# Rework of the node-degree stage into quad-row layout, with a new split of slot scaling between two engines and a new threshold for the overflow route

A Trainium2 kernel in raw Bass, reviewed for correctness before it was run.

## The reference

~~~python
import numpy as np
import jax
import jax.numpy as jnp
def _softmax(x, axis=-1):
    return jax.nn.softmax(x, axis=axis)
def _gelu(x):
    return jax.nn.gelu(x, approximate=True)
def _silu(x):
    return jax.nn.silu(x)
def _sigmoid(x):
    return jax.nn.sigmoid(x)
def _layernorm(x, axis=-1, eps=1e-05):
    m = jnp.mean(x, axis=axis, keepdims=True)
    v = jnp.var(x, axis=axis, keepdims=True)
    return (x - m) / jnp.sqrt(v + eps)
def _scatter_add(tgt, idx, src, axis=0):
    return tgt.at[idx].add(src)
def _segment_sum(src, seg, n):
    return jax.ops.segment_sum(src, seg, n)
kernel_name = 'mk_gnn_resnorm_d2_gnn_r32_f313f8'
def setup_inputs(seed: int=0):
    np.random.seed(seed)
    _w = jnp.asarray
    def _rec_inputs():
        import jax
        import jax.numpy as jnp
        _gk = jax.random.key(seed)
        x = -0.0001006 + 1 * jax.random.normal(jax.random.fold_in(_gk, 1), (50000, 96), jnp.float32)
        src = jax.random.randint(jax.random.fold_in(_gk, 2), (50000,), 0, 50000, jnp.int32)
        dst = jax.random.randint(jax.random.fold_in(_gk, 3), (50000,), 0, 50000, jnp.int32)
        _o = jnp.argsort(dst, stable=True)
        src = src[_o]
        dst = dst[_o]
        return (x, src, dst)
    x, src, dst = _rec_inputs()
    def _L0_gnn_setup():
        import jax, jax.numpy as jnp
        import numpy as np
        N_NODES = 50000
        N_EDGES = 25000
        D_MODEL = 96
        HEADS = 4
        key = jax.random.key(seed)
        ks = jax.random.split(key, 6)
        scale = 1.0 / np.sqrt(D_MODEL)
        return {'embeds': jax.random.normal(ks[0], (N_NODES, D_MODEL), dtype=jnp.float32), 'qW': jax.random.normal(ks[1], (D_MODEL, D_MODEL), dtype=jnp.float32) * scale, 'kW': jax.random.normal(ks[2], (D_MODEL, D_MODEL), dtype=jnp.float32) * scale, 'vW': jax.random.normal(ks[3], (D_MODEL, D_MODEL), dtype=jnp.float32) * scale, 'rows': jax.random.randint(ks[4], (N_EDGES,), 0, N_NODES, dtype=jnp.int32), 'cols': jax.random.randint(ks[5], (N_EDGES,), 0, N_NODES, dtype=jnp.int32)}
    _L0_gnn_all = _L0_gnn_setup()
    _L0_gnn_in = {k: v for k, v in _L0_gnn_all.items() if k in ('qW', 'kW', 'vW')}
    del _L0_gnn_all
    def _L1_gnn_setup():
        import jax, jax.numpy as jnp
        import numpy as np
        N_NODES = 50000
        def mish(y):
            return y * jnp.tanh(jax.nn.softplus(y))
        def gcn_conv(x, edge_index, W, b):
            n = x.shape[0]
            loop = jnp.arange(n, dtype=edge_index.dtype)
            src = jnp.concatenate([edge_index[0], loop])
            dst = jnp.concatenate([edge_index[1], loop])
            h = x @ W
            deg = jax.ops.segment_sum(jnp.ones_like(dst, dtype=h.dtype), dst, num_segments=n)
            dinv = jnp.where(deg > 0, jax.lax.rsqrt(deg), 0.0)
            norm = dinv[src] * dinv[dst]
            msg = h[src] * norm[:, None]
            agg = jax.ops.segment_sum(msg, dst, num_segments=n)
            return agg + b
        key = jax.random.key(seed)
        ks = jax.random.split(key, 5)
        d_in, d_out = (96, 96)
        x = jax.random.normal(ks[0], (N_NODES, d_in), dtype=jnp.float32)
        edge_index = jax.random.randint(ks[1], (2, 25000), 0, N_NODES, dtype=jnp.int64)
        W_gcn = jax.random.normal(ks[2], (d_in, d_out), dtype=jnp.float32) / np.sqrt(d_in)
        b_gcn = jnp.zeros((d_out,), dtype=jnp.float32)
        W_lin = jax.random.normal(ks[3], (d_in, d_out), dtype=jnp.float32) / np.sqrt(d_in)
        b_lin = jnp.zeros((d_out,), dtype=jnp.float32)
        return {'x': x, 'edge_index': edge_index, 'W_gcn': W_gcn, 'b_gcn': b_gcn, 'W_lin': W_lin, 'b_lin': b_lin}
    _L1_gnn_all = _L1_gnn_setup()
    _L1_gnn_in = {k: v for k, v in _L1_gnn_all.items() if k in ('W_gcn', 'b_gcn', 'W_lin', 'b_lin')}
    del _L1_gnn_all
    return {'x': x, 'src': src, 'dst': dst, 'L0_gnn_qW': _L0_gnn_in['qW'], 'L0_gnn_kW': _L0_gnn_in['kW'], 'L0_gnn_vW': _L0_gnn_in['vW'], 'L1_gnn_W_gcn': _L1_gnn_in['W_gcn'], 'L1_gnn_b_gcn': _L1_gnn_in['b_gcn'], 'L1_gnn_W_lin': _L1_gnn_in['W_lin'], 'L1_gnn_b_lin': _L1_gnn_in['b_lin']}
def reference(x, src, dst, L0_gnn_qW, L0_gnn_kW, L0_gnn_vW, L1_gnn_W_gcn, L1_gnn_b_gcn, L1_gnn_W_lin, L1_gnn_b_lin):
    import jax
    import jax.numpy as jnp
    def _L0_gnn_ref(embeds, qW, kW, vW, rows, cols):
        import jax, jax.numpy as jnp
        import numpy as np
        N_NODES = 50000
        N_EDGES = 25000
        D_MODEL = 96
        HEADS = 4
        nvar, d = embeds.shape
        dh = d // HEADS
        e = rows.shape[0]
        q = (embeds[rows] @ qW).reshape(e, HEADS, dh)
        k = (embeds[cols] @ kW).reshape(e, HEADS, dh)
        v = (embeds[cols] @ vW).reshape(e, HEADS, dh)
        scores = jnp.clip(jnp.einsum('ehd,ehd->eh', q, k), -10.0, 10.0)
        exp_s = jnp.exp(scores)
        norms = jax.ops.segment_sum(exp_s, rows, num_segments=nvar)[rows]
        w = exp_s / (norms + 1e-08)
        res = jax.ops.segment_sum(w[:, :, None] * v, rows, num_segments=nvar).reshape(nvar, d)
        return embeds + res
    def _L1_gnn_ref(x, edge_index, W_gcn, b_gcn, W_lin, b_lin):
        import jax, jax.numpy as jnp
        import numpy as np
        N_NODES = 50000
        def mish(y):
            return y * jnp.tanh(jax.nn.softplus(y))
        def gcn_conv(x, edge_index, W, b):
            n = x.shape[0]
            loop = jnp.arange(n, dtype=edge_index.dtype)
            src = jnp.concatenate([edge_index[0], loop])
            dst = jnp.concatenate([edge_index[1], loop])
            h = x @ W
            deg = jax.ops.segment_sum(jnp.ones_like(dst, dtype=h.dtype), dst, num_segments=n)
            dinv = jnp.where(deg > 0, jax.lax.rsqrt(deg), 0.0)
            norm = dinv[src] * dinv[dst]
            msg = h[src] * norm[:, None]
            agg = jax.ops.segment_sum(msg, dst, num_segments=n)
            return agg + b
        x_gcn = gcn_conv(x, edge_index, W_gcn, b_gcn)
        x_skip = x @ W_lin + b_lin
        return mish(x_gcn + x_skip)
    edge_index = jnp.stack([src, dst])
    x = _layernorm(x + _L0_gnn_ref(x, L0_gnn_qW, L0_gnn_kW, L0_gnn_vW, src, dst), axis=-1)
    x = _layernorm(x + _L1_gnn_ref(x, edge_index, L1_gnn_W_gcn, L1_gnn_b_gcn, L1_gnn_W_lin, L1_gnn_b_lin), axis=-1)
    return x
_drawn_inputs = setup_inputs
def setup_inputs(seed=0):
    import zlib
    import numpy as np
    out = dict(_drawn_inputs(seed))
    spreads = {'L1_gnn_b_gcn': (0.0, 0.1), 'L1_gnn_b_lin': (0.0, 0.1)}
    factors = {}
    for name, (base, spread) in spreads.items():
        noise = np.random.default_rng([zlib.crc32(name.encode()), seed]).standard_normal(out[name].shape)
        drawn = base * np.exp(spread * noise) if base else spread * noise
        out[name] = jnp.asarray(drawn.astype(out[name].dtype))
    for name, factor in factors.items():
        out[name] = (out[name] * factor).astype(out[name].dtype)
    return out
~~~

## The kernel before

This version passed the check below.

Parts that the change does not touch are left out, as marked.

~~~python
import concourse.bass as bass
from concourse import mybir
from contextlib import ExitStack
F32 = mybir.dt.float32
F16 = mybir.dt.float16
I32 = mybir.dt.int32
ALU = mybir.AluOpType
ACT = mybir.ActivationFunctionType
AX = mybir.AxisListType.X
P = 128
QUAD = 4
EPS_LN = 1e-5
EPS_NORM = 1e-8
LIMIT = 10.0
ROUND = 1.5 * 2 ** 23
ACT_SET = "natural_log_exp_and_others"
class Shared:
    pass
class Steps:
    def __init__(self, eng, sem, per, i):
        self.eng, self.sem, self.per, self.i, self.k = eng, sem, per, i, 0
    def done(self, ins):
# ... lines 23 to 62 left out
def slots_by_block(nc, e, tag, key, other):
    ET, NB, NPB = e.ET, e.NB, e.NPB
    OV = NB
    HI, LO = 32, 16
    CH = 4
    LK = 14
    with ExitStack() as c:
        def sb(name, shape, dt=F32):
            return c.enter_context(nc.sbuf_tensor(tag + name, shape, dt))
        def sem(name):
            return c.enter_context(nc.semaphore(tag + name))
# ... lines 74 to 83 left out
        with ExitStack() as c1:
            hot = c1.enter_context(nc.sbuf_tensor(tag + "hot", [P, ET, 64], F16))
            hotT = c1.enter_context(nc.sbuf_tensor(tag + "hotT", [P, ET // 2, P], F16))
            hist = c1.enter_context(nc.sbuf_tensor(tag + "hist", [HI, ET, LO], F32))
            seen = c1.enter_context(nc.sbuf_tensor(tag + "seen", [P, ET + 2, LO], F16))
            turned = c1.enter_context(nc.sbuf_tensor(tag + "turned", [P, 4, CH // 2, P], F16))
            near = c1.enter_context(nc.sbuf_tensor(tag + "near", [P, 4, CH, P], F16))
            prod = c1.enter_context(nc.sbuf_tensor(tag + "prod", [P, 2, LK, LO], F32))
            s_seen0 = sem("s_seen_zeroed")
            with nc.Block() as block:
                @block.gpsimd
                def _(pool):
                    pool.memset(seen[:, :, :], 0.0).then_inc(s_seen0, 1)
                    pool.memset(hot[:, :, 48:64], 0.0).then_inc(s_seen0, 1)
                    pool.wait_ge(s_seen0, 2)
                @block.vector
# ... lines 100 to 120 left out
            with ExitStack() as c2:
                def bank(name, dt=F32):
                    return c2.enter_context(nc.psum_tensor(tag + name, [P, 2048 // (4 if dt == F32 else 2)], dt))
# ... lines 124 to 134 left out
                NC = ET // CH
# ... lines 136 to 168 left out
                def _(act):
# ... lines 170 to 176 left out
                    def keep(u, s, h):
                        after(act, s_Tc, u)
                        act.activation(hotT[:, bass.ds(u * (CH // 2), CH // 2), :], turned[:, s, :, :], ACT.Copy).then_inc(s_kept, 1)
                    chunks(act, [(0, keep), (1, near_)])
                @block.vector
                def _(dve):
# ... lines 183 to 191 left out
                    def reduce(u, s, h):
                        after(dve, s_near, u)
                        dve.tensor_reduce(rank[:, bass.ds(u * CH, CH)], near[:, s, :, :], AX, ALU.add).then_inc(s_red, 1)
                    chunks(dve, [(0, copies), (2, reduce)])
            s_scan = sem("s_scanned")
# ... lines 197 to 212 left out
            with ExitStack() as c2:
                pL = [c2.enter_context(nc.psum_tensor(f"{tag}pL{i}", [P, 512], F32)) for i in range(2)]
# ... lines 215 to 231 left out
                def _(dve):
                    def pick(u, s, h):
                        after(dve, s_look, u)
                        after(dve, s_base, u, 2)
                        dve.tensor_tensor(prod[:, s, :, :], pL[s][:, 0:LK * LO].rearrange("p (a b) -> p a b", b=LO),
                                          hot[:, bass.ds(u * LK, LK), HI:HI + LO], ALU.mult).then_inc(s_pick, 1)
                    def add(u, s, h):
                        after(dve, s_pick, u)
                        dve.tensor_reduce(base[:, bass.ds(u * LK, LK)], prod[:, s, :, :], AX, ALU.add).then_inc(s_base, 1)
                    pipeline(dve, ET // LK, 2, [(0, pick), (1, add)])
        with ExitStack() as c1:
            pA = c1.enter_context(nc.psum_tensor(tag + "pA", [P, 512], F32))
            pB = c1.enter_context(nc.psum_tensor(tag + "pB", [P, 512], F32))
            s_pre = sem("s_pre")
            block = c1.enter_context(nc.Block())
            FOUND = e.steps_done + 4
            @block.tensor
            def _(pe):
                pe.wait_ge(e.steps, FOUND)
                pe.matmul(pA[:, 0:ET], e.earlier16[:, :], ov16[:, :], start=True, stop=True)
                pe.matmul(pB[:, 0:ET], e.ones16[:, :], ov16[:, :], start=True, stop=True).then_inc(s_pre, 1)
            @block.vector
            def _(dve):
                ch = Chain(dve, e)
                ch.done(dve.tensor_tensor(rank[:, :], rank[:, :], base[:, :], ALU.add))
                ch.done(dve.tensor_scalar(t1[:, :], rank[:, :], float(P), None, ALU.is_ge))
                ch.done(dve.scalar_tensor_tensor(t1[:, :], b[:, :], float(NB), t1[:, :], ALU.is_lt, ALU.mult))
                ch.done(dve.tensor_copy(ov16[:, :], t1[:, :]))
                assert ch.k == FOUND
                ch.done(dve.tensor_tensor(ovb16[:, :], t1[:, :], b[:, :], ALU.mult))
                dve.wait_ge(s_pre, 1)
                ch.done(dve.tensor_tensor_scan(t2[:, :], e.ones[:, 0:1].to_broadcast([P, ET]), pB[:, 0:ET], 0.0, ALU.mult, ALU.add))
                ch.done(dve.tensor_copy(e.over[:, e.over_at:e.over_at + 1], t2[:, ET - 1:ET]))
                ch.done(dve.tensor_tensor(t2[:, :], t2[:, :], pB[:, 0:ET], ALU.subtract))
                ch.done(dve.tensor_tensor(t2[:, :], t2[:, :], pA[:, 0:ET], ALU.add))
                ch.done(dve.tensor_tensor(t2[:, :], t2[:, :], rank[:, :], ALU.subtract))
                ch.done(dve.tensor_tensor(t2[:, :], t2[:, :], t1[:, :], ALU.mult))
                ch.done(dve.tensor_tensor(rank[:, :], rank[:, :], t2[:, :], ALU.add))
                ch.done(dve.tensor_scalar(t2[:, :], b[:, :], -1.0, float(OV), ALU.mult, ALU.add))
                ch.done(dve.tensor_tensor(t2[:, :], t2[:, :], t1[:, :], ALU.mult))
                ch.done(dve.tensor_tensor(b[:, :], b[:, :], t2[:, :], ALU.add))
        with ExitStack() as c1:
            W = NB + 1
            BY_ACT = {0: (0, 1), 1: (0, 1), 2: (1,)}
            hot_b = c1.enter_context(nc.sbuf_tensor(tag + "hot_b", [P, 4, CH, W + 1], F16))
            hot_s = c1.enter_context(nc.sbuf_tensor(tag + "hot_s", [P, 4, CH, 2, P], F16))
            slot = c1.enter_context(nc.sbuf_tensor(tag + "slot", [P, 4, len(BY_ACT), P], F16))
            low = c1.enter_context(nc.sbuf_tensor(tag + "low", [P, W + 1], F32))
            value = c1.enter_context(nc.sbuf_tensor(tag + "value", [P, W + 1], F32))
            pTab = [c1.enter_context(nc.psum_tensor(f"{tag}pTab{i}", [P, 512], F32)) for i in range(2)]
            pOv = [c1.enter_context(nc.psum_tensor(f"{tag}pOv{i}", [P, 512], F32)) for i in range(2)]
            s_hot = sem("s_hot")
            s_slot = sem("s_slot")
            s_scaled = sem("s_scaled")
            s_tab = sem("s_tab")
            s_low = sem("s_low")
            NC = ET // CH
            block = c1.enter_context(nc.Block())
            @block.vector
            def _(dve):
                def hots(u, s, h):
                    after(dve, s_tab, u, 4)
                    t = bass.ds(u * CH, CH)
                    b_of, rank_of, vals_of = b[:, t], rank[:, t], (val_hi[:, t], val_lo[:, t])
                    for k in BY_ACT:
# ... lines 297 to 341 left out
            def _(act):
                def scaled(u, s, h):
                    after(act, s_slot, u)
                    after(act, s_tab, u, 4)
                    t = bass.ds(u * CH, CH)
                    vals_of = val_hi[:, t], val_lo[:, t]
                    for k, parts in BY_ACT.items():
                        for part in parts:
                            m = act.activation(hot_s[:, s, k, part, :], slot[:, s, k, :], ACT.Copy, scale=vals_of[part][:, k:k + 1])
                    m.then_inc(s_scaled, 1)
                pipeline(act, NC, 4, [(0, scaled)])
                act.wait_ge(s_tab, NC)
                act.activation(low[:, 0:W], pTab[1][:, 0:W], ACT.Copy).then_inc(s_low, 1)
                act.activation(low[:, W:W + 1], pOv[1][:, 0:1], ACT.Copy).then_inc(s_low, 1)
def degrees(nc, e, by_dst):
    NB, NPB, NQ = e.NB, e.NPB, e.NQ
    with ExitStack() as c:
        def sb(name, shape, dt=F32):
            return c.enter_context(nc.sbuf_tensor("deg_" + name, shape, dt))
        def sem(name):
            return c.enter_context(nc.semaphore("deg_" + name))
        hot = sb("hot", [P, 4, QUAD, NPB], F16)
        ov_lo = sb("ov_lo", [P, NPB], F16)
        ov_b = sb("ov_b", [P, NB], F16)
        log = sb("log", [NPB, NB])
        rows = sb("rows", [NQ, QUAD * NPB])
        pD = c.enter_context(nc.psum_tensor("deg_pD", [P, 512], F32))
        pR = c.enter_context(nc.psum_tensor("deg_pR", [P, 512], F32))
        s_ov = sem("s_ov_hot")
        s_hot = sem("s_hot")
        s_cnt = sem("s_counted")
        s_log = sem("s_log")
        s_turn = sem("s_turned")
        s_rows = sem("s_rows")
        s_out = sem("s_out")
        block = c.enter_context(nc.Block())
        @block.vector
        def _(dve):
            dve.tensor_scalar(ov_lo[:, :], e.iota16[:, 0:NPB], by_dst.lo[:, NB:NB + 1], None, ALU.is_equal).then_inc(s_ov, 1)
            dve.tensor_scalar(ov_b[:, :], e.iota16[:, 0:NB], by_dst.ov_b[:, 0:1], None, ALU.is_equal).then_inc(s_ov, 1)
            def hots(u, s, h):
                after(dve, s_cnt, u, 4)
                rows_in = by_dst.lo[:, bass.ds(u * QUAD, QUAD)]
                for j in range(QUAD):
                    m = dve.tensor_scalar(hot[:, s, j, :], e.iota16[:, 0:NPB], rows_in[:, j:j + 1], None, ALU.is_equal)
                m.then_inc(s_hot, 1)
            pipeline(dve, NQ, 4, [(0, hots)])
        @block.tensor
        def _(pe):
            pe.wait_ge(s_ov, 2)
            pe.matmul(pD[0:NPB, 0:NB], ov_lo[:, :], ov_b[:, :], start=True, stop=False, skip_group_check=True)
            def count(u, s, h):
                after(pe, s_hot, u)
                pe.sem_inc(e.carry, 1)
                counts = pD[0:NPB, bass.ds(u * QUAD, QUAD)]
                for j in range(QUAD):
                    m = pe.matmul(counts[:, j:j + 1], hot[:, s, j, :], e.ones16[:, 0:1], start=False, stop=True,
                                  skip_group_check=True)
                m.then_inc(s_cnt, 1)
            pipeline(pe, NQ, 4, [(0, count)])
            pe.wait_ge(s_log, 2)
            for j in range(QUAD):
                m = pe.transpose(pR[0:NQ, j * NPB:(j + 1) * NPB], e.dinv_b[:, j * NQ:(j + 1) * NQ], e.ident[0:NPB, 0:NPB])
            m.then_inc(s_turn, 1)
        @block.scalar
        def _(act):
            act.wait_ge(s_cnt, NQ)
            act.activation(log[:, :], pD[0:NPB, 0:NB], ACT.Ln, bias=e.ones[0:NPB, 0:1]).then_inc(s_log, 1)
            act.wait_ge(s_log, 1)
            act.activation(e.dinv_b[:, :], log[:, :], ACT.Exp, scale=-0.5).then_inc(s_log, 1)
            act.wait_ge(s_turn, 1)
            act.activation(rows[:, :], pR[0:NQ, 0:QUAD * NPB], ACT.Copy).then_inc(s_rows, 1)
            act.wait_ge(s_rows, 1)
            act.dma_start(e.dinv_rows.rearrange("(j b) p -> b j p", j=QUAD), rows[:, :].rearrange("b (j p) -> b j p", j=QUAD)).then_inc(s_out, 16)
            act.wait_ge(s_out, 16)
def attention(nc, e, by_src):
    N, D, H, DH, A, R1 = e.N, e.D, e.H, e.DH, e.A, e.R1
    NB, NPB, NQ = e.NB, e.NPB, e.NQ
    QN = QUAD * NPB
    LASTP = (N - (NQ - 1) * QN) // QUAD
    with ExitStack() as c:
        def sb(name, shape, dt=F32):
            return c.enter_context(nc.sbuf_tensor("a_" + name, shape, dt))
        def sem(name):
            h = c.enter_context(nc.semaphore("a_" + name))
            e.spare.append(h.num)
            return h
        bank = [c.enter_context(nc.psum_tensor(f"a_bank{i}", [P, 512], F32)) for i in range(8)]
        pHot, pDst, pSrc, pQ, pK, pAcc = bank[:6]
        pV = bank[6:8]
        ov_con = sb("ov_con", [P, A])
        with ExitStack() as c1:
            idx = c1.enter_context(nc.sbuf_tensor("ao_idx", [P, 2], I32))
            rows = c1.enter_context(nc.sbuf_tensor("ao_rows", [P, 2, D], F32))
            rowsT = c1.enter_context(nc.sbuf_tensor("ao_rowsT", [D, 2, P], F32))
            q_sb = c1.enter_context(nc.sbuf_tensor("ao_q", [P, D], F32))
            prod = c1.enter_context(nc.sbuf_tensor("ao_prod", [P, D], F32))
            score = c1.enter_context(nc.sbuf_tensor("ao_score", [P, H], F32))
# ... lines 440 to 463 left out
            def _(pool):
                with pool.If(e.fast(pool)):
                    pool.wait_ge(e.steps, done + 2)
                    for k in range(2):
                        pool.indirect_dma_start(rows[:, k, :], None, e.x[:, :],
# ... lines 469 to 471 left out
            def _(pe):
                with pe.If(e.fast(pe)):
                    pe.wait_ge(so_rows, 32)
                    pe.transpose(pHot[0:D, 0:P], rows[:, 0, :], e.ident[:, :])
                    pe.transpose(pHot[0:D, P:2 * P], rows[:, 1, :], e.ident[:, :]).then_inc(so_T, 1)
                    pe.wait_ge(so_Tc, 1)
                    pe.matmul(pQ[:, 0:D], rowsT[:, 0, :], e.q_w[:, :], start=True, stop=True)
# ... lines 479 to 481 left out
            def _(act):
                with act.If(e.fast(act)):
                    act.preload_act_table_set(ACT_SET)
                    act.wait_ge(so_T, 1)
                    act.activation(rowsT[:, :, :], pHot[0:D, 0:2 * P].rearrange("p (a b) -> p a b", a=2), ACT.Copy).then_inc(so_Tc, 1)
                    act.wait_ge(so_qkv, 1)
                    act.activation(q_sb[:, :], pQ[:, 0:D], ACT.Copy).then_inc(so_q, 1)
                    act.wait_ge(e.steps, done + 5)
                    act.activation(ov_con[:, D:A], score[:, :], ACT.Exp).then_inc(so_e, 1)
        RING = 6
        idx = [sb(f"idx{i}", [P, QUAD], I32) for i in range(RING)]
# ... lines 493 to 551 left out
        def _(act):
            def index(u, s, h):
                landed(act, d_rows, s, h, 16 * QUAD, 1)
                act.activation(idx[s][:, :], by_src.oth[:, bass.ds(u * QUAD, QUAD)], ACT.Copy).then_inc(s_idx, 1)
            def turned(u, s, h):
                after(act, s_hotT, u)
                after(act, s_srcT, u, 1)
                act.activation(hotT[:, :, :], pHot[0:NPB, :].rearrange("p (a b) -> p a b", a=QUAD), ACT.Copy).then_inc(s_hotTc, 1)
            def exps(u, s, h):
                after(act, s_clip, u)
                after(act, s_acc, u, 3)
                act.activation(con[s % 3][:, :, D:A], score[:, :].rearrange("p (j h) -> p j h", j=QUAD), ACT.Exp).then_inc(s_exp, 1)
            def turned2(u, s, h):
                after(act, s_dstT, u)
                after(act, s_kv, u, 1)
                act.activation(dstT[:, :, :], pDst[0:D, :].rearrange("p (a b) -> p a b", a=QUAD), ACT.Copy).then_inc(s_dstTc, 1)
            def turned3(u, s, h):
                after(act, s_srcT, u)
                after(act, s_q, u, 1)
                act.activation(srcT[:, :, :], pSrc[0:D, :].rearrange("p (a b) -> p a b", a=QUAD), ACT.Copy).then_inc(s_srcTc, 1)
            def queries(u, s, h):
                after(act, s_q, u)
                after(act, s_prod, u, 1)
                act.activation(q_sb[:, :, :], pQ[:, 0:QUAD * D].rearrange("p (a b) -> p a b", a=QUAD), ACT.Copy).then_inc(s_qc, 1)
            def rstd_(u, s, h):
                after(act, s_mv, u)
                after(act, s_rstd, u, 1)
                act.activation(lnv[:, :], mv[s % 2][:, :, 1], ACT.Ln, bias=e.eps[0:NPB, 0:1]).then_inc(s_lnv, 1)
                landed(act, d_out, s, h, 16, 1)
                act.activation(x1r[s][:, :, D], e.dinv_b[:, bass.ds(u * QUAD, QUAD)], ACT.Copy).then_inc(s_dcol, 1)
                after(act, s_lnv, u)
                after(act, s_x1, u, 2)
                act.activation(rstd[s % 2][:, :], lnv[:, :], ACT.Exp, scale=-0.5).then_inc(s_rstd, 1)
            def norm(u, s, h):
                after(act, s_shift, u)
# ... lines 587 to 596 left out
        def _(dve):
            def select(u, s, h):
                after(dve, s_acc, u, RING)
                dve.tensor_tensor(hot[s][:, :, :], e.iota[:, 0:NPB].unsqueeze(1).to_broadcast([P, QUAD, NPB]),
                                  by_src.lo[:, bass.ds(u * QUAD, QUAD)].unsqueeze(2).to_broadcast([P, QUAD, NPB]), ALU.is_equal).then_inc(s_hot, 1)
            def beyond(u, s, h):
                after(dve, s_acc, u, RING)
                dve.tensor_scalar(hot_ov[s][:, :, :], e.quad_rows[:, :, :], by_src.ov_row[:, bass.ds(u, 1)], None,
                                  ALU.is_equal).then_inc(s_hov, 1)
            def product(u, s, h):
                after(dve, s_qc, u)
# ... lines 608 to 615 left out
            def score_(u, s, h):
                after(dve, s_prod, u)
                after(dve, s_exp, u, 1)
                dve.tensor_reduce(score[:, :], prod[:, :, :].rearrange("p j (h d) -> p (j h) d", h=H), AX, ALU.add).then_inc(s_sc, 1)
            def recip(u, s, h):
                after(dve, s_den, u)
# ... lines 622 to 716 left out
def convolution(nc, e, by_dst):
    N, D, R1 = e.N, e.D, e.R1
    NB, NPB, NQ = e.NB, e.NPB, e.NQ
    QN = QUAD * NPB
    LASTP = (N - (NQ - 1) * QN) // QUAD
    with ExitStack() as c:
        def sb(name, shape, dt=F32):
            return c.enter_context(nc.sbuf_tensor("c_" + name, shape, dt))
        def sem(name):
            h = c.enter_context(nc.semaphore("c_" + name))
            e.spare.append(h.num)
            return h
        bank = [c.enter_context(nc.psum_tensor(f"c_bank{i}", [P, 512], F32)) for i in range(6)]
        pOwn, pSum, pY = bank[0], bank[1:3], bank[3:6]
        RING = 6
# ... lines 732 to 800 left out
        def _(act):
            def index(u, s, h):
                landed(act, d_rows, s, h, 16 * QUAD, 1)
                act.activation(idx[s][:, :], by_dst.oth[:, bass.ds(u * QUAD, QUAD)], ACT.Copy).then_inc(s_idx, 1)
            def logs(u, s, h):
                after(act, s_n, u)
                after(act, s_r, u, 1)
                act.activation(lg[:, :], n_[s % 2][:, :], ACT.Ln, bias=e.two[0:NPB, 0:1]).then_inc(s_lg, 1)
            def scale_own(u, s, h):
                landed(act, d_own, s, h, 32)
# ... lines 811 to 814 left out
            def recips(u, s, h):
                after(act, s_lg, u)
                after(act, s_t, u, 2)
                act.activation(r_[s % 2][:, :], lg[:, :], ACT.Exp, scale=-1.0).then_inc(s_r, 1)
            def turned(u, s, h):
                after(act, s_ownT, u)
                after(act, s_y, u, 3)
                act.activation(ownT[s % 3][:, :], pOwn[0:R1, 0:QN], ACT.Copy).then_inc(s_ownTc, 1)
            def capped(u, s, h):
                after(act, s_y, u)
                after(act, s_u, u, 1)
                act.activation(cap[:, :], pY[s % 3][0:NPB, 0:QUAD * D], ACT.Relu, bias=e.twenty[0:NPB, 0:1], scale=-1.0).then_inc(s_cap, 1)
                after(act, s_cap, u)
                after(act, s_n, u, 2)
                act.activation(u_[s % 2][:, :], cap[:, :], ACT.Exp, bias=e.twenty[0:NPB, 0:1], scale=-1.0).then_inc(s_u, 1)
            def rstd_(u, s, h):
                after(act, s_mv, u)
                after(act, s_rstd, u, 1)
                act.activation(lnv[:, :], mv[s % 2][:, :, 1], ACT.Ln, bias=e.eps[0:NPB, 0:1]).then_inc(s_lnv, 1)
                after(act, s_lnv, u)
                after(act, s_res, u, 2)
# ... lines 836 to 949 left out
def general(nc, e):
    N, D, H, DH, A, ET, NT, LASTN, DUMP, ROWS = e.N, e.D, e.H, e.DH, e.A, e.ET, e.NT, e.LASTN, e.DUMP, e.ROWS
    src_i, dst_i, src_f, dst_f, ident, below, dump, ones = e.src_i, e.dst_i, e.src_f, e.dst_f, e.ident, e.below, e.dump, e.ones
    with ExitStack() as ctx:
        def sem(name):
            return ctx.enter_context(nc.semaphore("g_" + name, num=e.spare.pop()))
        dinv = ctx.enter_context(nc.sbuf_tensor("g_dinv", [P, NT], F32))
        with ExitStack() as c1:
            zero = c1.enter_context(nc.sbuf_tensor("g_zero", [P, 25 * A], F32))
# ... lines 959 to 978 left out
        with ExitStack() as c2:
            hi_i = c2.enter_context(nc.sbuf_tensor("hi_i", [P, ET], I32))
            lo_i = c2.enter_context(nc.sbuf_tensor("lo_i", [P, ET], I32))
            hi_f = c2.enter_context(nc.sbuf_tensor("hi_f", [P, ET], F32))
            lo_f = c2.enter_context(nc.sbuf_tensor("lo_f", [P, ET], F32))
            cols_i = c2.enter_context(nc.sbuf_tensor("cols_i", [P, NT], I32))
            cols = c2.enter_context(nc.sbuf_tensor("cols", [P, NT], F16))
            hot_hi = c2.enter_context(nc.sbuf_tensor("hot_hi", [P, 2, NT], F16))
            hot_lo = c2.enter_context(nc.sbuf_tensor("hot_lo", [P, 2, P], F16))
            logdeg = c2.enter_context(nc.sbuf_tensor("logdeg", [P, NT], F32))
            deg = c2.enter_context(nc.psum_tensor("deg", [P, NT], F32))
# ... lines 990 to 1032 left out
            def _(act):
                with act.If(e.slow(act)):
# ... lines 1035 to 1038 left out
                    act.activation(dinv[:, :], logdeg[:, :], ACT.Exp, scale=-0.5).then_inc(s_log, 1)
                    act.wait_ge(s_log, 2)
        with ExitStack() as c3:
            def tsb(name, shape, dt=F32):
                return c3.enter_context(nc.sbuf_tensor(name, shape, dt))
            def bank(name):
                return c3.enter_context(nc.psum_tensor(name, [P, 512], F32))
# ... lines 1046 to 1066 left out
            for layer in range(2):
                W = A if layer == 0 else D
                table = e.sums0 if layer == 0 else e.sums1
                key_all = src_f if layer == 0 else dst_f
                with ExitStack() as c4:
                    L = f"l{layer}_"
# ... lines 1073 to 1087 left out
                    DVE_STEPS = 13 if layer == 0 else 8
# ... lines 1089 to 1124 left out
                    def _(pool):
                        with pool.If(e.slow(pool)):
                            with pool.Fori(0, ET) as i:
                                pool.wait_ge(s_st, i * 3 + 3)
                                pool.sem_inc(s_carry, 1)
                                if layer == 0:
                                    pool.indirect_dma_start(rows[:, 0, :], None, e.x[:, :],
                                                            bass.IndirectOffsetOnAxis(ap=gs[:, 0:1], axis=0)).then_inc(s_rows, 16)
                                    pool.indirect_dma_start(rows[:, 1, :], None, e.x[:, :],
                                                            bass.IndirectOffsetOnAxis(ap=gd[:, 0:1], axis=0)).then_inc(s_rows, 16)
                                else:
                                    pool.indirect_dma_start(rows[:, 0, :], None, e.x1s_plain[:, :],
                                                            bass.IndirectOffsetOnAxis(ap=gs[:, 0:1], axis=0)).then_inc(s_rows, 16)
                                pool.wait_ge(s_totc, i + 1)
                                pool.sem_inc(s_carry, 1)
# ... lines 1140 to 1143 left out
                    def _(pe):
                        with pe.If(e.slow(pe)):
                            with pe.Fori(0, ET) as i:
                                pe.wait_ge(s_st, i * 3 + 3)
                                t = pe.transpose(pkey[:, :], key[:, 0:1].to_broadcast([P, P]), ident[:, :])
                                if layer == 0:
                                    pe.wait_ge(s_rows, i * 32 + 32)
                                    pe.sem_inc(s_carry, 1)
                                    pe.transpose(pT[0:D, 0, :], rows[:, 0, :], ident[:, :])
# ... lines 1153 to 1160 left out
                                if layer == 1:
                                    pe.wait_ge(s_rows, i * 16 + 16)
                                pe.sem_inc(s_carry, 1)
                                pe.matmul(ptot[:, 0:W], same[:, :], contrib[:, 0:W] if layer == 0 else rows[:, 0, :],
                                          start=True, stop=True).then_inc(s_tot, 1)
                    if layer == 0:
                        @block.scalar
                        def _(act):
                            with act.If(e.slow(act)):
                                act.preload_act_table_set(ACT_SET)
                                with act.Fori(0, ET) as i:
                                    act.wait_ge(s_T, i + 1)
                                    act.activation(rowsT[:, :, :], pT[0:D, 0:2, :], ACT.Copy).then_inc(s_Tc, 1)
                                    act.wait_ge(s_qkv, i + 1)
                                    act.activation(q_sb[:, :], pq[:, :], ACT.Copy).then_inc(s_q, 1)
                                    act.wait_ge(s_sc, i + 1)
                                    act.activation(contrib[:, D:A], score[:, :], ACT.Exp).then_inc(s_e, 1)
                if layer == 0:
                    dense(nc, e, dinv, 0)
        dense(nc, e, dinv, 1)
def dense(nc, e, dinv, layer):
    N, D, H, DH, NT, A, LASTN = e.N, e.D, e.H, e.DH, e.NT, e.A, e.LASTN
    ident, ones, eps, bias2 = e.ident, e.ones, e.eps, e.bias2
    with ExitStack() as c:
        L = f"d{layer}_"
        def tsb(name, shape, dt=F32):
            return c.enter_context(nc.sbuf_tensor(L + name, shape, dt))
        def sem(name):
            return c.enter_context(nc.semaphore(L + name, num=e.spare.pop()))
# ... lines 1190 to 1204 left out
        pT = c.enter_context(nc.psum_tensor(L + "pT", [P, 512], F32))[0:D, 0:2 * P].rearrange("p (a b) -> p a b", a=2)
        py = c.enter_context(nc.psum_tensor(L + "py", [P, 512], F32))[:, 0:D]
# ... lines 1207 to 1223 left out
        INS = 2 if layer == 0 else 3
        OUTS = 2 if layer == 0 else 1
        DVE_STEPS = 9 if layer == 0 else 12
# ... lines 1227 to 1231 left out
        def _(sp):
            with sp.If(e.slow(sp)):
                def body(i, n):
                    at = bass.ds(i * P, n)
                    sp.wait_ge(s_out, i * OUTS * 16)
                    if layer == 0:
                        sp.dma_start(xin[0:n, :], e.x[at, :]).then_inc(s_in, 16)
# ... lines 1239 to 1244 left out
                    if layer == 0:
                        sp.dma_start(e.x1_plain[at, :], y1[0:n, :]).then_inc(s_out, 16)
                        sp.dma_start(e.x1s_plain[at, :], y2[0:n, :]).then_inc(s_out, 16)
                    else:
                        sp.dma_start(e.out[at, :], y1[0:n, :]).then_inc(s_out, 16)
                loop(sp, body)
                sp.wait_ge(s_out, NT * OUTS * 16)
        @block.vector
        def _(dve):
# ... lines 1254 to 1290 left out
        if layer == 1:
            @block.tensor
            def _(pe):
                with pe.If(e.slow(pe)):
                    def body(i, n):
                        pe.wait_ge(s_agg, i + 1)
                        pe.sem_inc(s_carry, 1)
                        pe.transpose(pT[:, 0, 0:n], agg[0:n, :], ident[0:n, 0:n])
                        pe.transpose(pT[:, 1, 0:n], xin[0:n, :], ident[0:n, 0:n]).then_inc(s_T, 1)
                        pe.wait_ge(s_Tc, i + 1)
                        pe.sem_inc(s_carry, 1)
                        pe.matmul(py[0:n, :], rT[:, 0, 0:n], e.g_w[:, :], start=True, stop=False)
                        pe.matmul(py[0:n, :], rT[:, 1, 0:n], e.lin_w[0:D, :], start=False, stop=False)
                        pe.matmul(py[0:n, :], ones[0:2, 0:n], bias2[:, :], start=False, stop=True).then_inc(s_lin, 1)
                    loop(pe, body)
        @block.scalar
        def _(act):
            with act.If(e.slow(act)):
                def body(i, n):
                    if layer == 1:
                        act.wait_ge(s_T, i + 1)
                        act.activation(rT[:, :, 0:n], pT[:, :, 0:n], ACT.Copy).then_inc(s_Tc, 1)
                        act.wait_ge(s_cap, i + 1)
                        act.activation(y2[0:n, :], h[0:n, :], ACT.Exp).then_inc(s_e, 1)
                    act.wait_ge(s_var, i + 1)
                    act.activation(lnv[0:n, :], mv[0:n, 1:2], ACT.Ln, bias=eps[0:n, :]).then_inc(s_act, 1)
                    act.wait_ge(s_act, i + 1)
                    act.activation(rstd[0:n, :], lnv[0:n, :], ACT.Exp, scale=-0.5).then_inc(s_rstd, 1)
                act.preload_act_table_set(ACT_SET)
                loop(act, body)
def gnn(nc, x, src, dst, qW, kW, vW, gW, gb, lW, lb, out):
    N, D = x.shape
    E = src.shape[0]
    H = 4
    NPB = 108
    NQ = -(-N // (QUAD * NPB))
    NB = NQ * QUAD
    ET = -(-E // P)
    ET += -ET % 28
    LASTE = E - (P - 1) * ET
    NT = -(-N // P)
    A = D + H
    R1 = D + 4
    DUMP = N
    ROWS = N + P + (-(N + P)) % P
    assert NB + 2 <= 512 and ET <= 512 and N < 2 ** 16 and NPB < P and NQ % 4 == 0
    assert (N - (NQ - 1) * QUAD * NPB) % QUAD == 0
    with ExitStack() as ctx:
        def sb(name, shape, dt=F32):
            return ctx.enter_context(nc.sbuf_tensor(name, shape, dt))
        def sem(name):
            return ctx.enter_context(nc.semaphore(name))
# ... lines 1343 to 1348 left out
        e.sums0 = nc.dram_tensor("sums0", (ROWS, A), F32).ap()
        e.sums1 = nc.dram_tensor("sums1", (ROWS, D), F32).ap()
        e.x1_plain = nc.dram_tensor("x1_plain", (N, D), F32).ap()
        e.x1s_plain = nc.dram_tensor("x1s_plain", (N, D), F32).ap()
        e.x1_rows = nc.dram_tensor("x1_rows", (N, R1), F32).ap()
        e.dinv_rows = nc.dram_tensor("dinv_rows", (NB, NPB), F32).ap()
# ... lines 1355 to 1387 left out
        with ExitStack() as c1:
            s_ld, s_w, s_pad, s_c, s_d, s_lin = [c1.enter_context(nc.semaphore(n)) for n in
                                                 ("s_edges", "s_weights", "s_pads_set", "s_pool_constants", "s_dve_constants", "s_lin")]
            ints = c1.enter_context(nc.sbuf_tensor("ints", [P, 512], I32))
            ints_q = c1.enter_context(nc.sbuf_tensor("ints_q", [P, QUAD, NPB], I32))
            ints_s = c1.enter_context(nc.sbuf_tensor("ints_s", [P, NQ], I32))
            ints_d = c1.enter_context(nc.sbuf_tensor("ints_d", [P, 1], I32))
# ... lines 1395 to 1430 left out
            def _(dve):
# ... lines 1432 to 1438 left out
                dve.tensor_copy(e.iota[:, :], ints[:, 0:P]).then_inc(s_d, 1)
                dve.tensor_copy(e.iota16[:, :], ints[:, 0:NB + 2]).then_inc(s_d, 1)
                dve.tensor_copy(e.quad_rows[:, :, :], ints_q[:, :, :]).then_inc(s_d, 1)
                dve.tensor_copy(e.quad_start[:, :], ints_s[:, :]).then_inc(s_d, 1)
                dve.wait_ge(s_ld, 16 * 4)
                dve.tensor_copy(e.src_f[:, :], e.src_i[:, :]).then_inc(s_pad, 1)
                dve.tensor_copy(e.dst_f[:, :], e.dst_i[:, :]).then_inc(s_pad, 1)
                dve.wait_ge(s_pad, 4)
                dve.tensor_scalar_min(e.src_i[:, :], e.src_f[:, :], float(N - 1)).then_inc(s_pad, 1)
                dve.tensor_scalar_min(e.dst_i[:, :], e.dst_f[:, :], float(N - 1)).then_inc(s_pad, 1)
                dve.wait_ge(s_pad, 6)
                dve.wait_ge(s_d, 11)
        for k, (t, key, other) in enumerate((("src", e.src_f, e.dst_f), ("dst", e.dst_f, e.src_f))):
            v = tables[k]
            e.oth, e.lo, e.ov_b, e.ov_key, e.ov_row, e.over_at = v.oth, v.lo, v.ov_b, v.ov_key, v.ov_row, k
            slots_by_block(nc, e, t + "_", key[:, :], other[:, :])
        with ExitStack() as c1:
            block = c1.enter_context(nc.Block())
            @block.vector
            def _(dve):
                ch = Chain(dve, e)
                ch.done(dve.tensor_tensor(e.over[:, 0:1], e.over[:, 0:1], e.over[:, 1:2], ALU.max))
                ch.done(dve.tensor_scalar(e.flag[:, :], e.over[:, 0:1], -1.0, None, ALU.is_gt))
        degrees(nc, e, tables[1])
        attention(nc, e, tables[0])
        convolution(nc, e, tables[1])
        general(nc, e)
def kernel(**inputs):
    import numpy as np
    import concourse.bacc as bacc
    from concourse.bass_utils import run_bass_kernel_spmd
    nc = bacc.Bacc("TRN2", target_bir_lowering=False, num_devices=1)
    names = ("x", "src", "dst", "L0_gnn_qW", "L0_gnn_kW", "L0_gnn_vW",
             "L1_gnn_W_gcn", "L1_gnn_b_gcn", "L1_gnn_W_lin", "L1_gnn_b_lin")
    arrays, aps = {}, []
    for n in names:
        a = np.ascontiguousarray(inputs[n])
        arrays["in_" + n] = a
        aps.append(nc.dram_tensor("in_" + n, a.shape, mybir.dt.from_np(a.dtype), kind="ExternalInput").ap())
    out = nc.dram_tensor("out", inputs["x"].shape, F32, kind="ExternalOutput").ap()
    gnn(nc, *aps, out)
    r = run_bass_kernel_spmd(nc, [arrays], core_ids=[0])
    return r.results[0]["out"]
~~~

## The change

The degree stage now counts a whole quad of blocks with one wide matmul, in place of four one-column matmuls. A sliding window over a band with a single column of ones routes the counts of quad u to row u of PSUM. The inverse square roots therefore come out in the layout `dinv_rows` wants and can be stored at once, while four transposes produce `dinv_b`. The slot tables give ScalarE one more scaled one-hot per chunk, and the general route is chosen only when more than 128 edges overflow their blocks.

~~~diff
--- before.py
+++ after.py
@@ -271,9 +271,9 @@
                 ch.done(dve.tensor_tensor(t2[:, :], t2[:, :], t1[:, :], ALU.mult))
                 ch.done(dve.tensor_tensor(b[:, :], b[:, :], t2[:, :], ALU.add))
         with ExitStack() as c1:
             W = NB + 1
-            BY_ACT = {0: (0, 1), 1: (0, 1), 2: (1,)}
+            BY_ACT = {0: (0, 1), 1: (0, 1), 2: (0, 1)}
             hot_b = c1.enter_context(nc.sbuf_tensor(tag + "hot_b", [P, 4, CH, W + 1], F16))
             hot_s = c1.enter_context(nc.sbuf_tensor(tag + "hot_s", [P, 4, CH, 2, P], F16))
             slot = c1.enter_context(nc.sbuf_tensor(tag + "slot", [P, 4, len(BY_ACT), P], F16))
             low = c1.enter_context(nc.sbuf_tensor(tag + "low", [P, W + 1], F32))
@@ -359,27 +359,39 @@
         def sb(name, shape, dt=F32):
             return c.enter_context(nc.sbuf_tensor("deg_" + name, shape, dt))
         def sem(name):
             return c.enter_context(nc.semaphore("deg_" + name))
+        QN = QUAD * NPB
         hot = sb("hot", [P, 4, QUAD, NPB], F16)
-        ov_lo = sb("ov_lo", [P, NPB], F16)
-        ov_b = sb("ov_b", [P, NB], F16)
-        log = sb("log", [NPB, NB])
-        rows = sb("rows", [NQ, QUAD * NPB])
+        band = sb("band", [P, 2 * NQ], F16)
+        inside = sb("inside", [P, NQ])
+        ov_quad = sb("ov_quad", [P, NQ], F16)
+        ov_in = sb("ov_in", [P, NQ])
+        ov_at = sb("ov_at", [P, 1])
+        ov_hot = sb("ov_hot", [P, QN], F16)
+        log = sb("log", [NQ, QN])
+        rows = sb("rows", [NQ, QN])
         pD = c.enter_context(nc.psum_tensor("deg_pD", [P, 512], F32))
         pR = c.enter_context(nc.psum_tensor("deg_pR", [P, 512], F32))
-        s_ov = sem("s_ov_hot")
+        done = e.steps_done
         s_hot = sem("s_hot")
         s_cnt = sem("s_counted")
         s_log = sem("s_log")
         s_turn = sem("s_turned")
-        s_rows = sem("s_rows")
         s_out = sem("s_out")
         block = c.enter_context(nc.Block())
         @block.vector
         def _(dve):
-            dve.tensor_scalar(ov_lo[:, :], e.iota16[:, 0:NPB], by_dst.lo[:, NB:NB + 1], None, ALU.is_equal).then_inc(s_ov, 1)
-            dve.tensor_scalar(ov_b[:, :], e.iota16[:, 0:NB], by_dst.ov_b[:, 0:1], None, ALU.is_equal).then_inc(s_ov, 1)
+            ch = Chain(dve, e)
+            ch.done(dve.memset(band[:, :], 0.0))
+            ch.done(dve.memset(band[:, NQ:NQ + 1], 1.0))
+            ch.done(dve.tensor_scalar(inside[:, :], by_dst.ov_row[:, :], float(QN), None, ALU.is_lt))
+            ch.done(dve.scalar_tensor_tensor(inside[:, :], by_dst.ov_row[:, :], 0.0, inside[:, :], ALU.is_ge, ALU.mult))
+            ch.done(dve.tensor_copy(ov_quad[:, :], inside[:, :]))
+            ch.done(dve.tensor_tensor(ov_in[:, :], inside[:, :], by_dst.ov_row[:, :], ALU.mult))
+            ch.done(dve.tensor_reduce(ov_at[:, :], ov_in[:, :], AX, ALU.add))
+            ch.done(dve.tensor_scalar(ov_hot[:, :], e.quad_rows[:, :, :].rearrange("p j n -> p (j n)"), ov_at[:, 0:1], None, ALU.is_equal))
+            assert ch.k == done + 8
             def hots(u, s, h):
                 after(dve, s_cnt, u, 4)
                 rows_in = by_dst.lo[:, bass.ds(u * QUAD, QUAD)]
                 for j in range(QUAD):
@@ -387,33 +399,33 @@
                 m.then_inc(s_hot, 1)
             pipeline(dve, NQ, 4, [(0, hots)])
         @block.tensor
         def _(pe):
-            pe.wait_ge(s_ov, 2)
-            pe.matmul(pD[0:NPB, 0:NB], ov_lo[:, :], ov_b[:, :], start=True, stop=False, skip_group_check=True)
+            pe.wait_ge(e.steps, done + 8)
+            pe.matmul(pD[0:NQ, 0:QN], ov_quad[:, :], ov_hot[:, :], start=True, stop=False, skip_group_check=True)
             def count(u, s, h):
                 after(pe, s_hot, u)
                 pe.sem_inc(e.carry, 1)
-                counts = pD[0:NPB, bass.ds(u * QUAD, QUAD)]
-                for j in range(QUAD):
-                    m = pe.matmul(counts[:, j:j + 1], hot[:, s, j, :], e.ones16[:, 0:1], start=False, stop=True,
-                                  skip_group_check=True)
-                m.then_inc(s_cnt, 1)
+                pe.matmul(pD[0:NQ, 0:QN], band[:, bass.ds(NQ - u, NQ)], hot[:, s, :, :].rearrange("p j n -> p (j n)"), start=False,
+                          stop=isinstance(u, int) and u == NQ - 1, skip_group_check=True).then_inc(s_cnt, 1)
             pipeline(pe, NQ, 4, [(0, count)])
             pe.wait_ge(s_log, 2)
             for j in range(QUAD):
-                m = pe.transpose(pR[0:NQ, j * NPB:(j + 1) * NPB], e.dinv_b[:, j * NQ:(j + 1) * NQ], e.ident[0:NPB, 0:NPB])
+                m = pe.transpose(pR[0:NPB, j * NQ:(j + 1) * NQ], rows[:, j * NPB:(j + 1) * NPB], e.ident[0:NQ, 0:NQ])
             m.then_inc(s_turn, 1)
         @block.scalar
         def _(act):
+            act.preload_act_table_set(ACT_SET)
             act.wait_ge(s_cnt, NQ)
-            act.activation(log[:, :], pD[0:NPB, 0:NB], ACT.Ln, bias=e.ones[0:NPB, 0:1]).then_inc(s_log, 1)
+            act.activation(log[:, :], pD[0:NQ, 0:QN], ACT.Ln, bias=e.ones[0:NQ, 0:1]).then_inc(s_log, 1)
             act.wait_ge(s_log, 1)
-            act.activation(e.dinv_b[:, :], log[:, :], ACT.Exp, scale=-0.5).then_inc(s_log, 1)
+            act.activation(rows[:, :], log[:, :], ACT.Exp, scale=-0.5).then_inc(s_log, 1)
+            act.wait_ge(s_log, 2)
+            act.dma_start(e.dinv_rows.rearrange("(q j) p -> q (j p)", j=QUAD), rows[:, :]).then_inc(s_out, 16)
             act.wait_ge(s_turn, 1)
-            act.activation(rows[:, :], pR[0:NQ, 0:QUAD * NPB], ACT.Copy).then_inc(s_rows, 1)
-            act.wait_ge(s_rows, 1)
-            act.dma_start(e.dinv_rows.rearrange("(j b) p -> b j p", j=QUAD), rows[:, :].rearrange("b (j p) -> b j p", j=QUAD)).then_inc(s_out, 16)
+            act.activation(e.dinv_b[:, :].rearrange("p (q j) -> p j q", j=QUAD), pR[0:NPB, 0:NB].rearrange("p (j q) -> p j q", j=QUAD),
+                           ACT.Copy).then_inc(s_log, 1)
+            act.wait_ge(s_log, 3)
             act.wait_ge(s_out, 16)
 def attention(nc, e, by_src):
     N, D, H, DH, A, R1 = e.N, e.D, e.H, e.DH, e.A, e.R1
     NB, NPB, NQ = e.NB, e.NPB, e.NQ
@@ -1457,9 +1469,9 @@
             @block.vector
             def _(dve):
                 ch = Chain(dve, e)
                 ch.done(dve.tensor_tensor(e.over[:, 0:1], e.over[:, 0:1], e.over[:, 1:2], ALU.max))
-                ch.done(dve.tensor_scalar(e.flag[:, :], e.over[:, 0:1], -1.0, None, ALU.is_gt))
+                ch.done(dve.tensor_scalar(e.flag[:, :], e.over[:, 0:1], float(P), None, ALU.is_gt))
         degrees(nc, e, tables[1])
         attention(nc, e, tables[0])
         convolution(nc, e, tables[1])
         general(nc, e)
~~~

## The check

The check is the build for the chip, then a run in the instruction-level simulator with its race detector on. The run must end, and the outputs must be finite and agree with the reference within bounds. The ways it can end:

A. it passes
B. a data race: two accesses to the same memory (SBUF, PSUM or DRAM) that nothing orders, a PSUM bank conflict among them
C. a semaphore race: a wait that different increments can meet, or an increment or clear that is not ordered with a wait and can change what the wait sees
D. deadlock or hang: instructions wait on each other for ever, whether the build finds the cycle, the simulator stops, or the run times out
E. NaN or inf turns up in an output or on the way
F. wrong values: finite, but they differ from the reference by more than the check allows
G. a read of memory that was never written or still holds another tile's data, or an access out of bounds
H. the build refuses the kernel: no space, an operand or instruction that the hardware rules do not allow, or a check of the builder such as low-precision accumulation
I. the chip stops the program with an error

## The review, before the run

Constants: NPB = 108, QN = 432, NQ = 116, NB = 464, ET = 392.

**Band window.** `band` has 232 columns with the 1.0 at column 116, and the stationary operand is `band[:, bass.ds(NQ - u, NQ)]`. For u = 0 it covers 116..231, with the one at index 0. For u = 115 it covers 1..116, with the one at index 115. Row u alone receives the counts, and no slice leaves the tile. Both memsets pass through `ch.done`, and PE waits for `done + 8`. There are exactly eight `ch.done` calls, and the assert checks this.

**PSUM pD.** The opening matmul has start=True and writes all of [116, 432], which is 1728 bytes of one bank. It clears and then sets the written bits everywhere that is read later. The other 116 matmuls use start=False on the same region, so each adds zero outside row u. Ln reads exactly that region after `act.wait_ge(s_cnt, NQ)`, and each trip increments `s_cnt` once. If the last u is a register value, stop is never set. Per the Trainium skill's PSUM page, the last-matmul flag has no effect on hardware, and `skip_group_check=True` is on every matmul of the group.

**Overflow edges.** A valid `ov_row` lies in [0, 432) for one quad only. `inside` marks that quad, `ov_at` is the position, and `ov_hot` compares it with `quad_rows`, as `beyond` does in attention. An empty slot with no quad gets `ov_at` = 0 and a hot column, but its `ov_quad` row is all zero, so it adds nothing. An empty key equal to N would land at position 320 of quad 115, which is padding.

**Layouts.** `rows[q, j*108+p]` goes to `dinv_rows[4q+j, p]`. The transposes give `pR[p, j*116+q]`, using 464 columns and a 116×116 identity. The rearranged Copy puts it at `dinv_b[p, 4q+j]`, which the attention code slices as `bass.ds(u * QUAD, QUAD)`.

**Semaphores.** Only ScalarE increments `s_log`. Ln makes it 1 and Exp makes it 2. Copy makes it 3, and only after `s_turn`, which follows PE's wait for 2. The DMA starts after `wait_ge(s_log, 2)`. DMA and PE both only read `rows`. The final waits on `s_log` 3 and `s_out` 16 close both outputs before the block ends.

**Ring of hot.** DVE refills a slot after `after(dve, s_cnt, u, 4)`, and PE reads after `after(pe, s_hot, u)`. The increment now sits on the single matmul that reads all four j parts.

**BY_ACT.** `slot` keeps three entries, and ScalarE writes six products per chunk instead of five. `s_scaled` still rides on the last of them, and reuse still waits on `s_tab`. DVE must skip k = 2, part 0. That code is not shown, but part 0 of k = 0 and 1 was already handled this way.

**Threshold.** With `-1.0` the flag was always set, so the earlier pass exercised only the general route. With `float(P)` the drawn edges take the fast route. Block counts average about 108 with deviation about 10.4. Expected excess over 128 is roughly 50 to 60 edges in total, with spread near 20, which fits 128 slots. A result of exactly 128 still fits. The fast code is unchanged, but it and the new degrees now decide the output.

**Space, numerics, uninitialised reads.** The stage adds about 1 KiB per partition. Counts are exact in fp32, and the bias of one keeps Ln at or above zero. `log`, `rows` and the used part of pR are fully written before they are read.

**Least trust.** The descending offset `NQ - u`, if u is a register expression, must be accepted by the builder for a stationary operand. Next come the fast route, which the previous pass did not vouch for, and the encoding of `ov_row`, whose producer is not shown.

Chances: A 79%, B 3%, C 2%, D 2%, E 1%, F 5%, G 2%, H 5%, I 1%.

Forecast: A

## The result

The version passed the check.

## Which parts matter

Each of these was run through the same check:

- the change without its part at lines 408 to 1461 (from `act.wait_ge(s_cnt, NQ)`) of the kernel before: was refused by the build ("AssertionError: activation partition size mismatch: AP[0] has 116 partitions, AP[1] has 108 partitions /   line 1488, in kernel: gnn(nc, *aps, out) /   line 1471, in gnn: degrees(nc, e, tables[1])")

## Why

**What the runs decide.** The whole change passes. The one partial run leaves out the later part, from `act.wait_ge(s_cnt, NQ)` on, and the build refuses it: "AP[0] has 116 partitions, AP[1] has 108 partitions". That fits NQ = 116 and NPB = 108. The new `log` is [NQ, QN], while the old Ln still reads `pD[0:NPB, 0:NB]`. So the new tile shapes and the new ScalarE reads must go together. That run stopped before any value was computed, so it says nothing about numerics, races or the new threshold.

**Routing counts to rows.** `band` is zero except column NQ = 116, and trip u takes `band[:, bass.ds(NQ - u, NQ)]`. The 1.0 lies at index 116 − (116 − u) = u, so only row u receives the column sums of `hot`. The last trip, u = 115, covers columns 1 to 116 and stays inside the 232. A start of `NQ - u - 1` would have put the 1.0 at index u + 1: every quad one row too low, and the last quad lost. Not run.

**Accumulation in one bank.** The first matmul, with `start=True`, writes all of `pD[0:NQ, 0:QN]`, 432 fp32 columns or 1728 of 2048 bytes. The 116 that follow use `start=False` over the same region and add zero outside their row. Had a later one used `start=True`, it would have overwritten the earlier rows' counts. Not run. The Trainium skill's page "PSUM — Partial Sum Buffer" says the last-matmul flag has no effect on hardware, so the condition behind `stop=` carries no weight there.

**Order of the Vector setup.** The setup is eight `ch.done` calls, held by `assert ch.k == done + 8`, and PE waits for the same number with `pe.wait_ge(e.steps, done + 8)`. A smaller number would have let PE read `ov_hot` before it was written. Not run.

**Order on `rows` and `dinv_b`.** Ln raises `s_log` to 1 and Exp to 2. Both PE's transposes and `act.wait_ge(s_log, 2)` before the store need 2. The third increment comes from the Copy behind `act.wait_ge(s_turn, 1)`, which itself follows PE's wait, so it cannot satisfy a wait early. The store and the transposes only read `rows`. ScalarE waits for `s_log` 3 and `s_out` 16 before leaving the block.

**Layout.** Old and new agree that block 4q + j, row p holds one value. `rows[q, j*108+p]` is stored to `dinv_rows[4q+j, p]`. The transpose puts it at `pR[p, j*116+q]`, and the rearranged Copy puts it at `dinv_b[p, 4q+j]`.

**Ring of `hot`.** One matmul per trip reads all four parts of a slot and raises `s_cnt`. `after(dve, s_cnt, u, 4)` therefore frees a slot only when its sole reader is done.

**BY_ACT.** ScalarE now writes k = 2, part 0 of `hot_s`, with `s_scaled` on the sixth product. The race detector passed, so no unordered second writer was found.

**Not settled.** No run shows which route the new threshold selects on these inputs. From the graph, about 50 edges beyond their blocks per table, against 128, points to the fast route; this is an estimate. `general` fills its own `dinv`, so if that route was taken the pass does not vouch for the values that `degrees` computes. The split in `BY_ACT` and the threshold were not run alone.

## On a chip

The Trainium skill's page "ScalarE: Activation LUTs" calls ScalarE's Ln and Exp table approximations and measured `exp` off by up to 165 ULP for inputs in [1, 2). No chip run is shown, so agreement within the bounds there, and any gain in speed, are open.

## The review in hindsight

The forecast was right. The steps it rested on were counting the band window at both ends (indices 0 and 115), matching the eight `ch.done` calls with PE's `done + 8`, and following one value from `rows` to both `dinv_rows` and `dinv_b`. The main worry, that the builder might not accept `NQ - u` as an offset, was closed by the build.

Two statements were firmer than the printed code allows. "With `-1.0` the flag was always set, so the earlier pass exercised only the general route" gets its first half from the comparison, since a count of edges is never below zero. Its second half depends on how `e.fast` and `e.slow` read the flag, and those definitions are left out. It should have been marked as an inference. So should "With `float(P)` the drawn edges take the fast route", which rests on the estimate of overflow and which no run confirms. Neither changed the outcome.

## What to carry to other kernels

When a stage's tile layout is turned round, follow one value from the first write to every later reader, and check the partition count of each operand: the partial version here was refused because one side had 116 partitions and the other 108. When a sliding window over a band steers results to rows, compute the first and the last window by hand. When one semaphore marks several steps, check that no later increment can satisfy an earlier wait. For a group accumulated in PSUM, check that no matmul but the first starts it and that its matmuls together write everything read later.
